# A change to a kernel

A Trainium2 kernel in Tile. Each change is traced through the code before it is run; then its result is given, and at the end why.

## The kernel

This version passes the check below. Parts that the changes do not touch are left out, as marked.

~~~python
import math
from contextlib import ExitStack
import concourse.bass as bass
import concourse.tile as tile
from concourse import mybir
from concourse.bass import ds
from concourse.masks import make_identity
from concourse._compat import with_exitstack
F32 = mybir.dt.float32
BF16 = mybir.dt.bfloat16
I32 = mybir.dt.int32
AF = mybir.ActivationFunctionType
ALU = mybir.AluOpType
AX = mybir.AxisListType
P = 128
CH = 16
ROUND = 16
RING = 64
BINS = 64
NBLK = 512
GT = 4
GL = 2
FAR = float(1 << 21)
NEG = -1e30
HUGE = 3e38
MINIT = -1e25
EPS = 1e-5
XM = 4
MARGIN = 8.0
AHEAD = 2
KEPT = 16
STAGES = 4
SPARE = 1.0
DRIFT = 15.0
XG_US = 2.4
RINGS = (64, 96)
XML = (4, 8)
LAGS = (0.0, 20.0)
XS = (4, 3)
LATE = 130.0
TAB = 512
QUAD = 1.22
GS = 4
RANK = dict(table=0, empty=0, gather=1, attend=1.6, prepare=2, mask=3, typed=3, late=4, query=1, behind=1.2, masks=1.4, early=1.8)
PLAN_US = None
GATHER_US = 1.303
LANES = 8
LANDS_US = 2.8
STORE_US = 8.0
HOP_US = 0.12
class When:
    def __init__(self):
        self.us = None
class Lock:
    def __init__(self):
        self.free, self.queue = 0.0, []
    def take(self):
        w = When()
        if self.free is None:
            self.queue.append(w)
        else:
            w.us, self.free = self.free, None
        return w
    def give(self, us):
        if self.queue:
            self.queue.pop(0).us = us
        else:
            self.free = us
class Work:
    def __init__(self, cols, rows=1.0):
        self.cols, self.rows = 4 * cols, rows
class Issue:
    def __init__(self, us, lands):
        self.us, self.lands = us, lands
class Clock:
    SPAN, RISE, HOLD = 3.413, 0.78, 0.42
    def __init__(self):
        self.window, self.busy, self.full = 0, 0.0, False
# ... lines 79 to 94 left out
    def __init__(self, us=0.0):
        self.free = {e: us for e in ("PE", "DVE", "ACT", "POOL", "SP", "DMA")}
        self.threads, self.born = [], 0
        self.clock = Clock()
        self.lanes, self.lag = [0.0] * LANES, 0.0
        self.spare = 0.0
    def spawn(self, steps, rank, us=0.0):
        self.born += 1
        t = [rank, self.born, us, steps, None]
        self.threads.append(t)
        self.step(t, None)
    def step(self, t, us):
        try:
            t[4] = t[3].send(us)
        except StopIteration:
            self.threads.remove(t)
    def start(self, t):
        engines, took, needs = t[4]
        us = t[2]
# ... lines 114 to 150 left out
def dve_us(n):
    return 0.15 + n / 960
def act_us(n):
    return 0.14 + n / 1200
def slot_profile(n, e, tiles):
    lam = e / n
    p, below, tail = math.exp(-lam), 0.0, []
    for s in range(int(4 * lam) + 64):
        below += p
        tail.append(n * (1.0 - below))
        p *= lam / (s + 1)
    out = []
    for t in range(tiles):
        allowed = max(0.1, t * P - math.sqrt(t * P))
        out.append(max(4, next(s for s, x in enumerate(tail) if x <= allowed)))
    return out
@with_exitstack
def gnn_kernel(ctx: ExitStack, tc: tile.TileContext, x, src, dst, etype, ntype, Wk, Wq, Wv, Wa,
               Watt, Wmsg, pri, skip, ln_g, ln_b, ff_w, ff_b, out):
    nc = tc.nc
    N, D = x.shape
    E = src.shape[0]
    L, NT = Wk.shape[:2]
    H, RT, HS = Watt.shape[1:4]
    NTILE = -(-N // P)
    NP = NTILE * P
    KB = NBLK // P
    BL = -(-E // NBLK)
    EC = KB * BL
    EP = P * EC
    ELAST = E - (P - 1) * EC
    assert D == P and H * HS == P and 0 < ELAST <= EC and NTILE < BINS and GT * P == 512
    ROWS = NP * RT
    ROW = 2 * P
    WIDTH = [ROW + 1, ROW]
    GROUPS = [list(range(a, min(a + GL, NTILE))) for a in range(0, NTILE, GL)]
# ... lines 187 to 191 left out
    WIDE = [list(range(a, min(a + GT, NTILE))) for a in range(0, NTILE, GT)]
    profile = slot_profile(N, E, NTILE)
    offset = [sum(profile[:t]) for t in range(NTILE)]
    SLOTS = sum(profile)
    assert max(profile) + 1 <= RING
    NODST = BINS * P - 1
    dram = ctx.enter_context(tc.tile_pool(name="dram", bufs=1, space=bass.MemoryType.DRAM))
    const = ctx.enter_context(tc.tile_pool(name="const", bufs=1))
    def dtile(name, shape, dt=F32):
        return dram.tile(shape, dt, tag=name, name=name)
# ... lines 202 to 211 left out
    def ctile(name, shape, dt=F32):
        return const.tile(shape, dt, tag=name, name=name)
# ... lines 214 to 216 left out
    nc.vector.memset(eps, EPS)
    def rows_bc(name, ap):
        t = ctile(name, [P, ap.shape[-1]])
        nc.sync.dma_start(out=t, in_=ap[None, :].to_broadcast([P, ap.shape[-1]]))
        return t
# ... lines 222 to 228 left out
    first = early.enter_context(tc.tile_pool(name="first", bufs=1))
    def load_typed(pool, name, w):
        t = pool.tile([P, NT, P], F32, tag=name, name=name)
        nc.sync.dma_start(out=t, in_=w.rearrange("t d o -> d t o"))
        return t
    def load_blocks(pool, name, w):
        t = pool.tile([P, RT, 2 * HS], F32, tag=name, name=name)
        nc.vector.memset(t, 0.0)
        for h in range(H):
            c = h % 2 * HS
            nc.sync.dma_start(out=t[h * HS : (h + 1) * HS, :, c : c + HS], in_=w[h].rearrange("t d o -> d t o"))
        return t
    def load_project(pool, layer):
        wk, wv = load_typed(pool, "wk", Wk[layer]), load_typed(pool, "wv", Wv[layer])
        wq = load_typed(pool, "wq", Wq[layer])
        return wk, wv, wq, *load_relations(pool, layer)
    def load_relations(pool, layer):
        bk, bv = load_blocks(pool, "bk", Watt[layer]), load_blocks(pool, "bv", Wmsg[layer])
        pr = pool.tile([P, RT], F32, tag="pr", name="pr")
        for h in range(H):
            nc.sync.dma_start(out=pr[h * HS : (h + 1) * HS], in_=pri[layer, h][None, :].to_broadcast([HS, RT]))
        nc.vector.tensor_scalar(pr, pr, float(HS) ** -0.5, None, op0=ALU.mult)
        nc.vector.tensor_tensor(bk, bk, pr[:, :, None].to_broadcast(list(bk.shape)), op=ALU.mult)
        return bk, bv
    keep = ExitStack()
    kp = keep.enter_context(tc.tile_pool(name="keep", bufs=1, side="right"))
    bounds = kp.tile([P, KB], F32, tag="bounds", name="bounds")
    prep = ExitStack()
    pp = prep.enter_context(tc.tile_pool(name="prep", bufs=1, side="right"))
    wk, wv = (load_typed(first, n, w[0]) for n, w in (("wk", Wk), ("wv", Wv)))
    init = first.tile([P, 2 * H + P], F32, tag="init", name="init")
# ... lines 260 to 264 left out
    def load_edges():
        landed = []
        for name, ap, fill in (("dst_i", dst, NODST), ("src_i", src, 0), ("typ_i", etype, 0)):
            us = yield "DVE", 1.4, ()
            edges[name] = t = pp.tile([P, EC], I32, tag=name, name=name)
# ... lines 270 to 275 left out
        us = yield "DVE", 0.2, ()
        prior = pp.tile([P, 1], I32, tag="prior")
        nc.vector.memset(prior, -1)
        pad = pp.tile([1, BL], I32, tag="pad")
        nc.vector.memset(pad, 0)
        ones1 = pp.tile([P, 1], F32, tag="ones1")
        nc.vector.memset(ones1, 1.0)
        us = yield "SP", 0.3, [us]
# ... lines 284 to 286 left out
        dst_f = pp.tile([P, EC + 1], F32, tag="dst_f")
# ... lines 288 to 290 left out
        tmp = pp.tile([P, EC], F32, tag="tmp")
        nc.vector.tensor_tensor(tmp, dst_f[:, :EC], dst_f[:, 1:], op=ALU.is_gt)
        us = yield "DVE", 1.8, ()
        bad = pp.tile([P, 1], F32, tag="bad")
        nc.vector.tensor_reduce(bad, tmp, axis=AX.X, op=ALU.add)
        us = yield "PE", Work(1), [us]
        bad_ps = prep_bank()
        nc.tensor.matmul(bad_ps[0:1, 0:1], bad, ones1, start=True, stop=True)
        us = yield "DVE", 0.2, [us]
        edges["flag"] = pp.tile([1, 1], I32, tag="flag", name="flag")
        nc.vector.tensor_copy(edges["flag"], bad_ps[0:1, 0:1])
        flagged.us = us
        yield "SP", 0.4, ()
        nc.sync.dma_start(out=dsort_rows, in_=edges["dst_i"])
        us = yield "DVE", 1.8, [landed[2]]
        edges["comb"] = comb = pp.tile([P, EC], I32, tag="comb", name="comb")
# ... lines 307 to 310 left out
    def run(steps):
        try:
            at = steps.send(None)
            while True:
                at = steps.send((0.0, at[0][0]) if isinstance(at[0], tuple) else 0.0)
        except StopIteration as end:
            return end.value
    def load_group(pool, tag, ap, t0, n, bufs):
        t = pool.tile([P, n, P], F32, tag=f"{tag}{n}", name=tag, bufs=bufs)
        nc.sync.dma_start(out=t, in_=ap[t0 * P : (t0 + n) * P].rearrange("(j p) d -> p j d", p=P))
        return t
    zeros = first.tile([P, GT * P], BF16, tag="zeros", name="zeros")
    nc.vector.memset(zeros, 0.0)
    def transposed(t, rows, n, needs):
        us = yield "PE", Work(n * P), needs
        for j in range(n):
            nc.tensor.transpose(t[:, j * P : (j + 1) * P], rows[:, j], ident)
        return t, us
    def typed(pool, tag, xT, types, M, cols, rows, opens, ends, clear, needs):
        ready, busy = [When() for _ in range(NT)], [When() for _ in range(NT)]
        masks, last = {}, [0.0]
        def mask():
            for t in range(NT):
                us = yield "DVE", dve_us(M), [*needs, busy[t - XM] if t >= XM else 0.0]
                xm = pool.tile([P, M], F32, tag=f"{tag}{M}", name=tag, bufs=XM)
                nc.vector.scalar_tensor_tensor(xm, types[:, :M], float(t), xT[:, :M], op0=ALU.is_equal, op1=ALU.mult)
                masks[t], ready[t].us, last[0] = xm, us, us
        plan.spawn(mask(), RANK["mask"])
        for t in range(NT):
            busy[t].us = yield "PE", Work(M * (len(cols) + len(rows))), [ready[t], clear]
            xm = masks.pop(t)
            if t == 0:
                for a in opens:
                    nc.tensor.matmul(a, zeros[:, :P], zeros[:, : a.shape[-1]], start=True, stop=False)
            todo = [(w, acc[:, :M], None) for w, acc in cols]
            todo += [(w, acc[:, c : c + P], slice(c, c + P)) for w, acc in rows for c in range(0, M, P)]
            for i, (w, to, c) in enumerate(todo):
                last_of = t == NT - 1 and i in ends
                if c is None:
                    nc.tensor.matmul(to, w[:, t], xm, start=False, stop=last_of)
                else:
                    nc.tensor.matmul(to, xm[:, c], w[:, t], start=False, stop=last_of)
        return busy[-1].us, last[0]
    def copied(pool, tag, acc, M, bufs, needs):
        us, e = yield ("ACT", "DVE"), (act_us(M), dve_us(M)), needs
        t = pool.tile([P, M], F32, tag=f"{tag}{M}", name=tag, bufs=bufs)
        if e == "ACT":
            nc.scalar.copy(t, acc[:, :M])
        else:
            nc.vector.tensor_copy(t, acc[:, :M])
        return t, us
    emptied = []
    def table_rows(banks, st, kT, vT, j, bk, bv, needs, free):
        nodes = slice(j * P, (j + 1) * P)
        width = 2 * HS
# ... lines 366 to 368 left out
        rows = P // width
        quad = rows if len(banks) >= rows else 1
        for t0 in range(0, RT, per):
            i = 2 * t0 // RT
            for kv, (cT, blk) in enumerate(((kT, bk), (vT, bv))):
                for g0 in range(0, rows, quad):
                    us = yield "PE", Work(TAB, QUAD if quad > 1 else width / P), [*needs, *emptied[-len(banks):][:quad]]
                    for g in range(g0, g0 + quad):
                        here = slice(g * width, (g + 1) * width)
                        tab = banks[len(emptied) % len(banks)]
                        nc.tensor.matmul(tab, cT[here, nodes], blk[here, t0 : t0 + per].rearrange("p t o -> p (t o)"),
                                         start=True, stop=True)
                        c0 = kv * P + g * width
                        done = When()
                        emptied.append(done)
                        halves[i].append(done)
                        def empty(to=st[i][:, :, c0 : c0 + width], tab=tab, done=done, us=us, i=i):
                            done.us, e = yield ("ACT", "DVE"), (act_us(TAB), dve_us(TAB)), [us, free[i]]
                            (nc.scalar.copy if e == "ACT" else nc.vector.tensor_copy)(
                                to, tab.rearrange("p (t o) -> p t o", o=width))
                        plan.spawn(empty(), RANK["empty"])
        return halves
    xperm_rows = lambda g: xperm[g[0] * P : (g[-1] + 1) * P].rearrange("(j p) d -> p j d", p=P)
    ap = early.enter_context(tc.tile_pool(name="ap", bufs=2))
    ps = early.enter_context(tc.tile_pool(name="ps", bufs=1, space=bass.MemoryType.PSUM))
    NC1 = NTILE + 1
    ov = ctile("ov", [P, NTILE, 2], I32)
    placed, known, searched = When(), When(), When()
    place32 = first.tile([P, NTILE], F32, tag="place32", name="place32")
    kinds_r = first.tile([P, RT], F32, tag="kinds_r", name="kinds_r")
    nc.gpsimd.iota(kinds_r, pattern=[[1, RT]], base=0, channel_multiplier=0, allow_small_or_imprecise_dtypes=True)
    def prep_bank():
        return ps.tile([P, GT * P], F32, tag="pb", name="pb")
    def places(posn, got):
        us = yield "PE", Work(P), [got]
        to = tabs[0]
        nc.tensor.transpose(to[:, :NTILE], posn, ident[:NTILE, :NTILE])
        us = yield "DVE", 0.3, [us]
        nc.vector.tensor_scalar(place32, to[:, :NTILE], float(RT), None, op0=ALU.mult)
        known.us = us
    def prepare():
        stage = ExitStack()
        sp = stage.enter_context(tc.tile_pool(name="search", bufs=2, side="right"))
        yield "POOL", 0.5, ()
        nid = pp.tile([P, NC1], F32, tag="nid")
        nc.gpsimd.iota(nid, pattern=[[1, NC1]], base=0, channel_multiplier=NTILE,
                       allow_small_or_imprecise_dtypes=True)
        yield "DVE", 0.3, ()
        ones_b = pp.tile([P, P], BF16, tag="ones_b")
        nc.vector.memset(ones_b, 1.0)
        blk_ps = prep_bank()
        CB = 5
        for t0 in range(0, NC1, CB):
            n = min(CB, NC1 - t0)
            us = yield "POOL", 1.5, ()
            cols = sp.tile([P, CB, P], F32, tag="cols", name="cols")
            nc.gpsimd.iota(cols, pattern=[[1, CB], [NTILE, P]], base=t0, channel_multiplier=0,
                           allow_small_or_imprecise_dtypes=True)
            for k in range(KB):
                us = yield "DVE", 0.5, [us]
                less = sp.tile([P, CB, P], BF16, tag="less", name="less")
                nc.vector.tensor_scalar(less, cols, bounds[:, k : k + 1], None, op0=ALU.is_gt)
                got = yield "PE", Work(n * 60), [us]
                for t in range(n):
                    c = k * NC1 + t0 + t
                    nc.tensor.matmul(blk_ps[:, c : c + 1], less[:, t], ones_b[:, 0:1], start=True, stop=True)
        us = yield "DVE", 1.0, [got]
        blk = pp.tile([P, NC1], F32, tag="blk")
        nc.vector.tensor_reduce(blk, blk_ps[:, : KB * NC1].rearrange("p (k t) -> p t k", k=KB), axis=AX.X, op=ALU.add)
        nc.vector.tensor_scalar(blk, blk, -1.0, 0.0, op0=ALU.add, op1=ALU.max)
        blk_i = pp.tile([P, NC1], I32, tag="blk_i")
        nc.vector.tensor_copy(blk_i, blk)
        searched.us = us
        begin = pp.tile([P, NC1], F32, tag="begin")
        seen = [us]
        for t0 in range(0, NC1, CB):
            n = min(CB, NC1 - t0)
            us = yield "POOL", n * GATHER_US, [us, *seen[-2:][:1]]
            part = sp.tile([P, CB, BL], I32, tag="part", name="part")
            for t in range(n):
                nc.gpsimd.indirect_dma_start(
                    out=part[:, t], out_offset=None, in_=dsort,
                    in_offset=bass.IndirectOffsetOnAxis(ap=blk_i[:, t0 + t : t0 + t + 1], axis=0),
                    bounds_check=NBLK - 1, oob_is_err=False)
            def count(t0=t0, n=n, part=part):
                yield "DVE", dve_us(n * BL), ()
                lt = sp.tile([P, CB, BL], BF16, tag="lt", name="lt")
                nc.vector.tensor_tensor(lt[:, :n], part[:, :n], nid[:, t0 : t0 + n, None].to_broadcast([P, n, BL]), op=ALU.is_lt)
                us = yield "DVE", dve_us(n * BL), ()
                nc.vector.tensor_reduce(begin[:, t0 : t0 + n], lt[:, :n], axis=AX.X, op=ALU.add)
                seen.append(us)
            if t0:
                yield "DVE", 0.0, [landed]
# ... lines 462 to 465 left out
        yield "DVE", 0.3, ()
        nc.vector.scalar_tensor_tensor(begin, blk, float(BL), begin, op0=ALU.mult, op1=ALU.add)
        stage.close()
        sp = stage.enter_context(tc.tile_pool(name="order", bufs=1, side="right"))
        yield "SP", 1.6, ()
        nt_i = pp.tile([P, NTILE], I32, tag="nt_i")
# ... lines 472 to 477 left out
        us = yield "DVE", 0.6, ()
        mine = pp.tile([P, NTILE, 4], F32, tag="mine")
        deg = pp.tile([P, NTILE], F32, tag="deg")
        nc.vector.tensor_sub(deg, begin[:, 1:], begin[:, :NTILE])
        us = yield "DVE", 0.2, ()
        bin_ = pp.tile([P, NTILE], F32, tag="bin_")
        nc.vector.tensor_scalar(bin_, deg, float(BINS - 1), -1.0, op0=ALU.min, op1=ALU.mult)
        got = yield "POOL", 2.0, ()
        bins = pp.tile([P, BINS], F32, tag="bins")
        nc.gpsimd.iota(bins, pattern=[[1, BINS]], base=1 - BINS, channel_multiplier=0,
                       allow_small_or_imprecise_dtypes=True)
        lanes = pp.tile([P, P], F32, tag="lanes")
        nc.gpsimd.iota(lanes, pattern=[[1, P]], base=0, channel_multiplier=0, allow_small_or_imprecise_dtypes=True)
        lane = pp.tile([P, 1], F32, tag="lane")
        nc.gpsimd.iota(lane, pattern=[[1, 1]], base=0, channel_multiplier=1, allow_small_or_imprecise_dtypes=True)
        BT = BINS * NTILE
        yield "DVE", dve_us(BT), [got]
        hot = sp.tile([P, BINS, NTILE], BF16, tag="hot", name="hot")
        nc.vector.tensor_tensor(hot, bin_[:, None, :].to_broadcast([P, BINS, NTILE]),
                                bins[:, :, None].to_broadcast([P, BINS, NTILE]), op=ALU.is_equal)
        us = yield "DVE", 0.3, ()
        upper = pp.tile([P, P], BF16, tag="upper")
        nc.vector.tensor_scalar(upper, lanes, lane, -1.0, op0=ALU.is_gt, op1=ALU.add)
        total = sp.tile([P, BT], F32, tag="total")
        ahead = sp.tile([P, BT], F32, tag="ahead")
        hot_f = hot.rearrange("p b t -> p (b t)")
        counted = us
        for lhs, to in ((ones_b, total), (upper, ahead)):
            for c0 in range(0, BT, 448):
                us = yield "PE", Work(112), [counted]
                n_ps = tabs[c0 // 448 % len(tabs)]
                nc.tensor.matmul(n_ps[:, :448], lhs, hot_f[:, c0 : c0 + 448], start=True, stop=True)
                us = yield "ACT", act_us(448), [us]
                nc.scalar.copy(to[:, c0 : c0 + 448], n_ps[:, :448])
        yield "DVE", 2 * dve_us(BT), [us]
        upto = total
        nc.vector.tensor_tensor_scan(upto, total, total, 0.0, op0=ALU.add, op1=ALU.max)
# ... lines 515 to 518 left out
        us = yield "DVE", dve_us(BT), ()
        pos_f = pp.tile([P, NTILE], F32, tag="pos_f")
        nc.vector.tensor_reduce(pos_f, upto.rearrange("p (b t) -> p t b", b=BINS), axis=AX.X, op=ALU.add)
        yield "SP", 0.4, [us]
        nc.sync.dma_start(out=posd.rearrange("(p t) c -> p (t c)", t=NTILE), in_=pos_f)
        got = yield "SP", 0.4, ()
        posn = pp.tile([NTILE, P], F32, tag="posn")
        nc.sync.dma_start(out=posn, in_=posd.rearrange("(t p) c -> t (p c)", p=P))
        plan.spawn(places(posn, got + 5.0), RANK["prepare"])
        us = yield "DVE", 1.0, ()
        pos = pp.tile([P, NTILE], I32, tag="pos")
# ... lines 530 to 534 left out
        place = pp.tile([P, 2, NTILE], F32, tag="place")
        place_i = pp.tile([P, 2, NTILE], I32, tag="place_i")
        nc.vector.tensor_scalar(place_i[:, 0], pos, P - 1, None, op0=ALU.bitwise_and)
        nc.vector.tensor_scalar(place_i[:, 1], pos, P.bit_length() - 1, None, op0=ALU.logical_shift_right)
        us = yield "DVE", 1.0, ()
        nc.vector.tensor_copy(place, place_i)
        rec_ps, spent = prep_bank(), [us]
        tiles4 = sp.tile([P, NTILE, 4], F32, tag="tiles4")
        nc.vector.tensor_copy(tiles4, lanes[:, :NTILE, None].to_broadcast([P, NTILE, 4]))
        for t in range(NTILE):
            us = yield "DVE", dve_us(P) + dve_us(4 * NTILE), spent[-3:][:1]
            here = sp.tile([P, P], F32, tag="here", name="here", bufs=3)
            nc.vector.tensor_scalar(here, lanes, place[:, 0, t : t + 1], None, op0=ALU.is_equal)
            what = sp.tile([P, NTILE, 4], F32, tag="what", name="what", bufs=3)
            nc.vector.scalar_tensor_tensor(what, tiles4, place[:, 1, t : t + 1],
                                           mine[:, t : t + 1].to_broadcast([P, NTILE, 4]), op0=ALU.is_equal, op1=ALU.mult)
            us = yield "PE", Work(4 * NTILE), [us]
            spent.append(us)
            nc.tensor.matmul(rec_ps[:, : 4 * NTILE], here, what.rearrange("p t c -> p (t c)"),
                             start=(t == 0), stop=(t == NTILE - 1))
        us = yield "DVE", dve_us(4 * NTILE), [us]
        nc.vector.tensor_copy(rec.rearrange("p t c -> p (t c)"), rec_ps[:, : 4 * NTILE])
        placed.us = us
        stage.close()
        sq = stage.enter_context(tc.tile_pool(name="slots", bufs=1, side="right"))
        us = yield "DVE", 0.3, [us]
        deg_p = sq.tile([P, NTILE], F32, tag="deg_p")
        nc.vector.tensor_copy(deg_p, rec[:, :, 1])
        ty = sq.tile([P, NTILE], F32, tag="ty")
        nc.vector.tensor_copy(ty, rec[:, :, 3])
        yield "DVE", 1.7, ()
        nc.vector.memset(idx_all, 0)
        got = yield "POOL", 0.5, [us]
        slot = sq.tile([P, RING], F32, tag="slot")
        nc.gpsimd.iota(slot, pattern=[[1, RING]], base=0, channel_multiplier=0, allow_small_or_imprecise_dtypes=True)
        for g in WIDE:
            n = len(g)
            xg = sq.tile([P, GT, P], F32, tag="xg", name="xg", bufs=2)
            if g[-1] == NTILE - 1:
                yield "DVE", 0.5, ()
                nc.vector.memset(xg, 0.0)
            for j, t in enumerate(g):
                us = yield "POOL", XG_US, ()
                nc.gpsimd.indirect_dma_start(
                    out=xg[:, j], out_offset=None, in_=x,
                    in_offset=bass.IndirectOffsetOnAxis(ap=rec[:, t, 2:3], axis=0),
                    bounds_check=N - 1, oob_is_err=False)
            yield "SP", 0.4, [us + 2.5 + DRIFT]
            nc.sync.dma_start(out=xperm_rows(g), in_=xg[:, :n])
        empty = sq.tile([P, SLOTS], F32, tag="empty")
        for t in range(NTILE):
            span = slice(offset[t], offset[t] + profile[t])
            us = yield "POOL", GATHER_US, ()
            nc.gpsimd.indirect_dma_start(
                out=idx_all[:, span], out_offset=None, in_=csort,
                in_offset=bass.IndirectOffsetOnAxis(ap=rec[:, t, 0:1], axis=1),
                bounds_check=EP - 1, oob_is_err=False)
            yield "DVE", 0.2, [got]
            nc.vector.tensor_scalar(empty[:, span], slot[:, : profile[t]], deg_p[:, t : t + 1], None, op0=ALU.is_ge)
        yield "DVE", dve_us(SLOTS), ()
# ... lines 595 to 597 left out
        many = sq.tile([P, NTILE], F32, tag="many")
# ... lines 599 to 602 left out
        us = yield "DVE", 0.8, ()
# ... lines 604 to 606 left out
        more = sq.tile([P, NTILE], BF16, tag="more")
        nc.vector.tensor_scalar(more, ov[:, :, 1], 0.0, None, op0=ALU.is_gt)
        ends = sq.tile([1, 2, NTILE], F32, tag="ends")
        nc.vector.tensor_scalar(ends[:, 0], slot[0:1, :NTILE], -1.0, float(NTILE), op0=ALU.mult, op1=ALU.add)
        nc.vector.tensor_scalar(ends[:, 1], slot[0:1, :NTILE], 1.0, None, op0=ALU.add)
        most = sq.tile([P, 1], F32, tag="most")
        nc.vector.tensor_reduce(most, ov[:, :, 1], axis=AX.X, op=ALU.max)
        us = yield "PE", Work(P), [us]
# ... lines 615 to 618 left out
        any_ = sq.tile([1, NTILE], F32, tag="any_")
        nc.vector.tensor_scalar(any_, most_ps[0:1, P : P + NTILE], 0.0, None, op0=ALU.is_gt)
        nc.vector.tensor_tensor(ends, ends, any_[:, None, :].to_broadcast([1, 2, NTILE]), op=ALU.mult)
        span1 = sq.tile([1, 2], F32, tag="span1")
# ... lines 623 to 625 left out
        top1 = sq.tile([1, 1], F32, tag="top1")
# ... lines 627 to 630 left out
        for g in WIDE:
            n = len(g)
            us = yield "DVE", dve_us(n * P), ()
            diag = sq.tile([P, GT, P], BF16, tag="diag", name="diag", bufs=2)
# ... lines 635 to 641 left out
            row = sq.tile([1, GT * P], F32, tag="row", name="row", bufs=2)
# ... lines 643 to 646 left out
        kinds = sq.tile([P, NT], F32, tag="kinds")
        nc.gpsimd.iota(kinds, pattern=[[1, NT]], base=0, channel_multiplier=0, allow_small_or_imprecise_dtypes=True)
        one_of = sq.tile([P, NTILE, NT], F32, tag="one_of")
        us = yield "DVE", dve_us(NTILE * NT), ()
        nc.vector.tensor_tensor(one_of, ty[:, :, None].to_broadcast([P, NTILE, NT]),
                                kinds[:, None, :].to_broadcast([P, NTILE, NT]), op=ALU.is_equal)
        for i in range(L):
            us = yield "SP", 0.4, ()
            sk = sq.tile([P, NT], F32, tag="sk", name=f"sk{i}")
            nc.sync.dma_start(out=sk, in_=skip[i][None, :].to_broadcast([P, NT]))
            us = yield "DVE", 2 * dve_us(NTILE * NT), [us + 3.0]
            pick = sq.tile([P, NTILE, NT], F32, tag="pick", name=f"pick{i}")
# ... lines 659 to 669 left out
    def apart(s, group):
        kept = [on_pool[0]] if on_pool[0] is not None else []
        tc.declare_no_dep(s.ins, group=group, keep=kept, reason="every node has rows of its own")
        tc.add_to_no_dep_group(group, s.ins)
        on_pool[0] = s.ins
    sts = [first.tile([P, RT // 2, ROW + 1], F32, tag=f"st{c}", name=f"st{c}") for c in range(STAGES)]
    made = [When() for _ in GROUPS]
    used = [When() for _ in GROUPS]
    columns = [None] * len(GROUPS)
    HALF = GL * P
    def bank(pool, name):
        return pool.tile([P, GT * P], F32, tag=name, name=name)
    tabs, kv, xb = [bank(ps, f"tab{i}") for i in range(5)], bank(ps, "kv"), bank(ps, "xb")
    def load_nodes(n0, n):
        t = ap.tile([P, GL, P], F32, tag="rows", name="rows", bufs=3)
        full = min(n, (N - n0) // P)
        if full < n:
            nc.vector.memset(t, 0.0)
        if full:
            nc.sync.dma_start(out=t[:, :full], in_=x[n0 : n0 + full * P].rearrange("(j p) d -> p j d", p=P))
        if full < n:
            left = N - n0 - full * P
            nc.sync.dma_start(out=t[:left, full], in_=x[n0 + full * P : N])
        return t
    read = []
    def first_typed(part):
        for i in part:
            if i == AHEAD:
                yield "SP", 0.0, [searched]
            g = GROUPS[i]
            n0, n = g[0] * P, len(g)
            M = n * P
            got = yield "SP", 0.9, read[-3:][:1] if i > 2 else ()
            rows = load_nodes(n0, n)
            ti = ap.tile([P, HALF], I32, tag="types_i", name="types_i")
            valid = min(M, N - n0)
            if valid < M:
                nc.vector.memset(ti, -1)
            nc.sync.dma_start(out=ti[:, :valid], in_=ntype[n0 : n0 + valid][None, :].to_broadcast([P, valid]))
            plan.spawn(one_typed(i, rows, ti, got + 3.0), RANK["typed"])
            read.append(masked_at[i])
    masked_at = [When() for _ in GROUPS]
    def one_typed(i, rows, ti, got):
        g = GROUPS[i]
        n = len(g)
        M = n * P
        us = yield "DVE", dve_us(M), [got] + ([masked_at[i - 2]] if i > 1 else [])
        tf = ap.tile([P, HALF], F32, tag="types", name="types")
        nc.vector.tensor_copy(tf[:, :M], ti[:, :M])
        xT, us = yield from transposed(xb, rows, n, [got] + ([masked_at[i - 1]] if i else []))
        end, masked_at[i].us = yield from typed(
            ap, "xm", xT, tf, M, [(wk, kv[:, :HALF]), (wv, kv[:, HALF:])], [], [kv], (1,),
            made[i - 1] if i else 0.0, [us])
        if i >= KEPT:
            yield "SP", 0.0, [used[i - KEPT]]
        kT, ks = yield from copied(ap, "kT", kv[:, :HALF], M, KEPT, [end])
        vT, vs = yield from copied(ap, "vT", kv[:, HALF:], M, KEPT, [end])
        columns[i] = kT, vT
        made[i].us = max(ks, vs)
    free, relations = [0.0] * STAGES, []
    def relation_blocks():
        us = yield "SP", 17.0, ()
        relations.extend(load_relations(first, 0))
        yield "DVE", 3.5, [us + 3.0]
    def numbered(st, c, t, needs):
        us = yield "DVE", 0.2, needs
        nc.vector.tensor_scalar(st[:, :, ROW], kinds_r[:, c * RT // 2 :][:, : RT // 2], place32[:, t : t + 1], None, op0=ALU.add)
        return us
    def first_tables(part):
        yield "SP", 0.0, [known]
        bk, bv = relations
        for i in part:
            g = GROUPS[i]
            yield "SP", 0.0, [made[i]]
            kT, vT = columns[i]
            for j, t in enumerate(g):
                dest = tables[0][t * P * RT : (t + 1) * P * RT].rearrange("(p t) c -> p t c", t=RT)
                use = [(2 * t + c) % STAGES for c in range(2)]
                halves = yield from table_rows(tabs, [sts[u] for u in use], kT, vT, j, bk, bv, [made[i]],
                                               [free[u] for u in use])
                for c, u in enumerate(use):
                    us = yield from numbered(sts[u], c, t, [free[u]])
                    halves[c].append(us)
                    free[u] = When()
                    plan.spawn(send(dest, c, sts[u], halves[c], free[u]), 0)
            used[i].us = plan.free["PE"]
    def send(dest, c, st, filled, done):
        us = yield "SP", 0.8, filled
        for s0 in (0, RT // 4):
            nc.sync.dma_start(out=dest[:, c * RT // 2 + s0 :][:, : RT // 4], in_=st[:, s0 : s0 + RT // 4])
        done.us = (yield "DMA", 5.4, [us]) + 2.0
    def first_states():
        for state in states:
            yield "SP", 5.5, [placed]
            nc.sync.dma_start(
                out=state.rearrange("(t p) c -> p t c", p=P),
                in_=init[:, None, :].to_broadcast([P, NTILE, 2 * H + P]),
            )
    plan = Plan()
    with tc.manual_schedule():
        plan.spawn(first_typed(range(AHEAD)), RANK["typed"])
        plan.spawn(load_edges(), RANK["prepare"], 1.0)
        plan.spawn(relation_blocks(), RANK["late"], 25.0)
        plan.run()
    unsorted = nc.values_load(edges["flag"][0:1, 0:1], min_val=0, max_val=E)
    with tc.If(unsorted > 0):
        sort_edges(tc, ident, edges["dst_i"], edges["comb"], dsort, csort, EC, NTILE, N, EP, tabs, sts[0])
        nc.sync.dma_start(out=edges["dst_i"], in_=dsort_rows)
    nc.vector.tensor_copy(bounds, edges["dst_i"].rearrange("p (k b) -> p k b", k=KB)[:, :, 0])
    prep.close()
    pp = keep.enter_context(tc.tile_pool(name="prep2", bufs=1, side="right"))
    with tc.manual_schedule():
        plan.spawn(first_typed(range(AHEAD, len(GROUPS))), RANK["typed"])
        plan.spawn(first_tables(range(len(GROUPS))), RANK["table"])
        plan.spawn(prepare(), RANK["prepare"], flagged.us + 6.0)
        plan.spawn(first_states(), RANK["late"])
# ... lines 786 to 788 left out
    ps = ctx.enter_context(tc.tile_pool(name="psl", bufs=1, space=bass.MemoryType.PSUM))
    tabs, ak, av = [bank(ps, f"tab{i}") for i in range(4)], bank(ps, "ak"), bank(ps, "av")
    xb, sb = bank(ps, "xb"), bank(ps, "sb")
    QC = GT * P - P
    g_bc = [rows_bc(f"g{i}", ln_g[i]) for i in range(L)]
# ... lines 794 to 796 left out
    nc.sync.dma_start(out=fw, in_=ff_w)
    low = ctile("low", [P, NTILE, 2], I32)
    bp = ctx.enter_context(tc.tile_pool(name="bp", bufs=2))
    NG = len(LAST)
    wqs = []
    group_of = {t: i for i, g in enumerate(LAST) for t in g}
    def gather(layer, ring, idx, s, place):
        nc.gpsimd.indirect_dma_start(
            out=ring[:, place], out_offset=None, in_=tables[layer],
            in_offset=bass.IndirectOffsetOnAxis(ap=idx[:, s : s + 1], axis=0),
            bounds_check=ROWS - 1, oob_is_err=False)
    def heads(t):
        return t.rearrange("p (h d) -> p h d", h=H)
    def attend(ring, pieces, pen, n, q, before, acc, landed, free, needs, read, after=None):
        got = yield "SP", 0.4, ()
        state = bp.tile([P, 2 * H + P], F32, tag="state", name="state")
        nc.sync.dma_start(out=state, in_=before)
        got += 2.5
        s0, sc = 0, None
        for r in pieces:
            m = r.stop - r.start
            kk = ring[:, r, :P]
            if after is not None:
                done = yield "ACT", act_us(m), landed[s0 : s0 + m]
                nc.scalar.copy(after[:, s0 : s0 + m], ring[:, r, ROW])
            us = yield "DVE", dve_us(m * P), [*landed[s0 : s0 + m], *needs]
            if sc is None:
                sc = sb[:, : (n + 1) * H].rearrange("p (s h) -> p s h", h=H)
            nc.vector.tensor_tensor(kk, kk, q[:, None, :].to_broadcast([P, m, P]), op=ALU.mult)
# ... lines 826 to 828 left out
        read.us = us
        yield "DVE", 3 * dve_us(n * H) + 0.2, [got]
        nc.vector.tensor_tensor(sc[:, :n], sc[:, :n], pen[:, :n, None].to_broadcast([P, n, H]), op=ALU.min)
        nc.vector.tensor_copy(sc[:, n], state[:, :H])
        top = bp.tile([P, H], F32, tag="top", name="top")
        nc.vector.tensor_reduce(top, sc.rearrange("p s h -> p h s"), axis=AX.X, op=ALU.max)
        us = yield "DVE", dve_us(n * H), ()
# ... lines 836 to 839 left out
        den = bp.tile([P, H], F32, tag="den", name="den")
        nc.vector.tensor_reduce(den, sc[:, :n].rearrange("p s h -> p h s"), axis=AX.X, op=ALU.add)
        nc.vector.tensor_tensor(state[:, H : 2 * H], state[:, H : 2 * H], sc[:, n], op=ALU.mult)
        nc.vector.tensor_tensor(den, den, state[:, H : 2 * H], op=ALU.add)
        nc.vector.tensor_tensor(heads(acc), heads(state[:, 2 * H :]),
                                sc[:, n, :, None].to_broadcast([P, H, HS]), op=ALU.mult)
        add = bp.tile([P, P], F32, tag="add", name="add", bufs=1)
        s0 = 0
        for r in pieces:
# ... lines 849 to 857 left out
            yield "DVE", dve_us(P), ()
            nc.vector.tensor_tensor(acc, acc, add, op=ALU.add)
            s0 += m
        return top, den
    def query_rows(fp, layer, n0, q):
        xo = fp.tile([P, GT, P], F32, tag="xs", name="xs", bufs=XS[layer])
        nc.sync.dma_start(out=xo[:, 0], in_=(hid if layer else xperm)[ds(n0, P)])
        kinds = fp.tile([P, GT * P], F32, tag="types", name="types", bufs=XS[layer])
        nc.sync.dma_start(out=kinds[:, :P], in_=tyrow[ds(n0, P)][None, :].to_broadcast([P, P]))
        nc.tensor.transpose(xb[:, :P], xo[:, 0], ident)
        for t in range(NT):
            xm = fp.tile([P, GT * P], F32, tag="xm", name="xm", bufs=XML[layer])
            nc.vector.scalar_tensor_tensor(xm[:, :P], kinds[:, :P], float(t), xb[:, :P], op0=ALU.is_equal, op1=ALU.mult)
            nc.tensor.matmul(av[:, :P], wqs[layer][:, t], xm[:, :P], start=(t == 0), stop=(t == NT - 1))
        qT = fp.tile([P, GT * P], F32, tag="yT", name="yT", bufs=1 + layer)
# ... lines 873 to 875 left out
    def attend_over(fp, layer, ring):
        rounds = nc.values_load(n_over[0:1, 0:1], min_val=0, max_val=E // ROUND + 1)
        nc.vector.tensor_copy(low, ov)
        with tc.For_i(0, rounds, 1):
# ... lines 880 to 882 left out
            with tc.For_i(begin, end, P) as n0:
                n0 = nc.s_assert_within(n0, 0, NP - P)
                lo = bp.tile([P, 2], I32, tag="lo", name="lo")
                nc.sync.dma_start(out=lo, in_=over[ds(n0, P)])
                wi = bp.tile([P, ROUND], I32, tag="wi", name="wi")
# ... lines 888 to 891 left out
                lo_f = bp.tile([P, 1], F32, tag="lo_f", name="lo_f")
                nc.vector.tensor_copy(lo_f, lo[:, 1:2])
                no = bp.tile([P, ROUND], F32, tag="no", name="no")
# ... lines 895 to 897 left out
                limit = bp.tile([P, ROUND], F32, tag="limit", name="limit")
                nc.vector.tensor_scalar(limit, no, -HUGE, HUGE, op0=ALU.mult, op1=ALU.add)
                nc.vector.scalar_tensor_tensor(no, no, NEG, limit, op0=ALU.mult, op1=ALU.add)
                q = bp.tile([P, P], F32, tag="qs", name="qs", bufs=1)
                query_rows(fp, layer, n0, q)
                if layer:
                    node = bp.tile([P, ROUND], I32, tag="node", name="node")
                    nc.vector.tensor_scalar(node, wi, RT.bit_length() - 1, None, op0=ALU.logical_shift_right)
                    nc.vector.tensor_scalar(wi, wi, RT - 1, None, op0=ALU.bitwise_and)
                    at = bp.tile([P, ROUND], F32, tag="at", name="at")
# ... lines 908 to 915 left out
                after = bp.tile([P, 2 * H + P], F32, tag="after", name="after", bufs=1)
# ... lines 917 to 923 left out
    def typed_cols(fp, xm_bufs, xT, types, M, maps, needs, rank="masks"):
        ready, busy = [When() for _ in range(NT)], [When() for _ in range(NT)]
        masks = {}
        def mask():
            for t in range(NT):
                us = yield "DVE", dve_us(M), [*needs, busy[t - xm_bufs] if t >= xm_bufs else 0.0]
                xm = fp.tile([P, GT * P], F32, tag="xm", name="xm", bufs=xm_bufs)
                nc.vector.scalar_tensor_tensor(xm[:, :M], types[:, :M], float(t), xT[:, :M], op0=ALU.is_equal, op1=ALU.mult)
                masks[t], ready[t].us = xm, us
# ... lines 933 to 939 left out
    def copied4(fp, tag, acc, M, needs, bufs=1):
        us, e = yield ("ACT", "DVE"), (act_us(M), dve_us(M)), needs
        t = fp.tile([P, GT * P], F32, tag=tag, name=tag, bufs=bufs)
        if e == "ACT":
            nc.scalar.copy(t[:, :M], acc[:, :M])
        else:
            nc.vector.tensor_copy(t[:, :M], acc[:, :M])
        return t, us
    def turned(t, cT, n, needs):
        us = yield "PE", Work(n * P), needs
        for j in range(n):
            nc.tensor.transpose(t[:, j * P : (j + 1) * P], cT[:, j * P : (j + 1) * P], ident)
        return us
    def norm(fp, h, n, bufs=1):
        us = yield "DVE", n * 0.55, ()
        mv = fp.tile([P, GT, 2], F32, tag="mv", name="mv", bufs=bufs)
        for j in range(n):
            bst = fp.tile([P, 6], F32, tag="bst", name="bst", bufs=2)
            nc.vector.bn_stats(bst, h[:, j])
            nc.vector.bn_aggr(mv[:, j], bst)
        us = yield "ACT", 1.6, [us]
        rs = fp.tile([P, GT], F32, tag="rs", name="rs", bufs=bufs)
        nc.scalar.activation(rs[:, :n], mv[:, :n, 1], AF.Sqrt, bias=eps)
        us = yield "DVE", 0.2 + n * dve_us(P), [us]
# ... lines 964 to 967 left out
    def load4(fp, tag, ap, t0, n, bufs):
        t = fp.tile([P, GT, P], F32, tag=tag, name=tag, bufs=bufs)
        nc.sync.dma_start(out=t[:, :n], in_=ap[t0 * P : (t0 + n) * P].rearrange("(j p) d -> p j d", p=P))
        return t
    def behind(fp, layer, i, hag, fetched, needs, weights, wa, at):
        g = LAST[i]
        t0, n = g[0], len(g)
        M = n * P
        lane = lanes[layer * (1 + i % 2)] if layer or i + 1 < NG else lanes[4]
        xb, acc, lock = lane
        turn = lock.take()
        xs, types, got = fetched
        xT, us = yield from transposed(xb, hag, n, [*needs, turn])
        at["hag"][i].us = us
        held = lane is lanes[4]
        us = yield from typed_cols(fp, XML[layer], xT, types, M, [(wa, acc)], [us, got] + ([at["kv"].take()] if held else []))
        yT, us = yield from copied4(fp, "yT", acc, M, [us], 1 + layer)
        if held:
            at["kv"].give(us)
        us = yield from turned(xb, yT, n, [us])
        y3 = xb.rearrange("p (j m) -> p j m", j=GT)[:, :n]
        us = yield "ACT", act_us(M) + 1.28, [us] + ([at["h"][i - 1 - layer]] if i > layer else [])
        h = fp.tile([P, GT, P], F32, tag="h", name="h", bufs=1 + layer)[:, :n]
        nc.scalar.activation(h, y3, AF.Tanh, scale=0.5)
        us = yield "DVE", dve_us(M), [us]
# ... lines 993 to 1001 left out
        us = yield "DVE", dve_us(M), ()
# ... lines 1003 to 1007 left out
    def project(fp, i, h, types, weights, lane, needs, at):
        g = LAST[i]
        t0, n = g[0], len(g)
        M = n * P
        wk, wv, wq, bk, bv = weights
        xb, _, lock = lane
# ... lines 1014 to 1016 left out
        xT, us = yield from transposed(xb, h, n, needs)
        at["h"][i].us = us + 2.0
        end = yield from typed_cols(fp, XML[0], xT, types, M, [(wk, ak), (wv, av)], [us, turn])
# ... lines 1020 to 1023 left out
        kT, ks = yield from copied4(fp, "kT", ak, M, [end])
        vT, vs = yield from copied4(fp, "vT", av, M, [end])
        plan.spawn(next_tables(i, kT, vT, bk, bv, max(ks, vs), at), RANK["table"])
        us = max(ks, vs)
# ... lines 1028 to 1037 left out
        lock.give(us)
    def next_tables(i, kT, vT, bk, bv, us, at):
        turn = locks["s"].take()
        for j, t in enumerate(LAST[i]):
            free, at["st"] = at["st"], [When(), When()]
            halves = yield from table_rows(tabs, at["rows"], kT, vT, j, bk, bv, [us, turn], free)
            for c in range(2):
                plan.spawn(store(t, c, at["rows"][c], halves[c], at["st"][c], at), RANK["table"])
        at["read"][i].us = plan.free["PE"]
        locks["s"].give(plan.free["PE"])
    def store(t, c, rows, filled, done, at):
        us = yield "SP", 0.8, filled
        dest = tables[1][t * P * RT : (t + 1) * P * RT].rearrange("(p t) c -> p t c", t=RT)
        nc.sync.dma_start(out=dest[:, c * RT // 2 :][:, : RT // 2], in_=rows)
        done.us = at["dma"] = max(us, at["dma"]) + 7.5
    def head(fp, i, h, lane, needs, at):
        xb, acc, lock = lane
        g = LAST[i]
        t0, n = g[0], len(g)
        M = n * P
        xT, us = yield from transposed(xb, h, n, needs)
        at["h"][i].us = at["ty"][i].us = us
        oT, us = yield from copied4(fp, "kT", xT, M, [us], 2)
        us = yield "PE", Work(M), [us] + ([at["z"][i - 2]] if i > 1 else [])
        for j in range(n):
            nc.tensor.matmul(acc[:, j * P : (j + 1) * P], oT[:, j * P : (j + 1) * P], fw, start=True, stop=True)
        got = yield "SP", 0.4, [at["out"][i - 4]] if i > 3 else ()
        res = load4(fp, "res", xperm, t0, n, 4)
        us = yield "DVE", dve_us(M), [us] + ([at["out"][i - 4]] if i > 3 else [])
        o = fp.tile([P, GT, P], F32, tag="o", name="o", bufs=4)[:, :n]
# ... lines 1068 to 1073 left out
        us = yield from norm(fp, o, n, 2)
        us = max(us + 1.3, min(us + LATE, at["end"]))
# ... lines 1076 to 1081 left out
        at["out"][i].us = us + 2.5
    def queries(rows, j, t, read, to, ready):
        us = yield "ACT", act_us(P), [rows[1], read]
        q = sb[:, QC:] if (profile[t] + 1) * H <= QC else ak[:, :P]
        nc.scalar.copy(q, rows[0][:, j])
        to[t] = q
        ready.us = us
    def cut(size):
        pieces = []
        for t in range(NTILE):
            a, b, mine_ = offset[t], offset[t] + profile[t], []
            while a < b:
                m = min(b - a, CH, size - a % size)
                mine_.append(slice(a % size, a % size + m))
                a += m
            pieces.append(mine_)
        return pieces
    def gathers(layer, ring, size, landed, freed):
        for s in range(SLOTS):
            us = yield "POOL", Issue(GATHER_US, LANDS_US), [freed[s - size]] if s >= size else []
            gather(layer, ring, idx_all, s, s % size)
            on_pool[0] = None
            landed[s].us = us + 2.5
        plan.lag = 0.0
    def attends(fp, layer, ring, pieces, st, weights, wa, landed, freed):
        at = {c: [When() for _ in LAST] for c in ("hag", "h", "read", "out", "z", "ty")}
# ... lines 1108 to 1110 left out
        rows, past = {}, [When() for _ in range(NTILE)]
        freed_to = [0]
        def free(m, us):
            for s in range(freed_to[0], freed_to[0] + m):
                freed[s].us = us
            freed_to[0] += m
        asked, inputs = [When() for _ in LAST], {}
        def load_inputs(i):
            g = LAST[i]
            got = yield "SP", 0.9, [at["ty"][i - XS[layer]]] if i >= XS[layer] else ()
            xs = load4(fp, "xs", hid if layer else xperm, g[0], len(g), XS[layer])
            types = fp.tile([P, GT * P], F32, tag="types", name="types", bufs=XS[layer])
            nc.sync.dma_start(out=types[:, : len(g) * P],
                              in_=tyrow[ds(g[0] * P, len(g) * P)][None, :].to_broadcast([P, len(g) * P]))
            inputs[i] = xs, types, got + 3.0
        def first_rows(i):
# ... lines 1127 to 1136 left out
            q = fp.tile([P, GT, P], F32, tag="qr", name="qr", bufs=2)
# ... lines 1138 to 1142 left out
        def early_rows():
            xb, acc, _ = lanes[3]
            free, sent = [0.0, 0.0], [0.0, 0.0]
            for i, g in list(enumerate(LAST))[2:]:
# ... lines 1147 to 1149 left out
                types = fp.tile([P, GT * P], F32, tag="tq", name="tq", bufs=2)
# ... lines 1151 to 1163 left out
        def load_rows(i):
            us = yield "SP", 0.4 * layer, [asked[i]] if not layer or i > 1 else ()
            if layer:
                rows[i] = load4(fp, "qr", qrows, LAST[i][0], len(LAST[i]), 2), us + 3.0
        def ask(t):
            i = group_of[t]
            plan.spawn(queries(rows[i], t - LAST[i][0], t,
                               (read[t - 1] if (profile[t - 1] + 1) * H <= QC else past[t - 1]) if t else 0.0,
                               qs, ready[t]), RANK["query"], plan.free["DVE"])
# ... lines 1173 to 1179 left out
        for i, g in enumerate(LAST):
# ... lines 1181 to 1183 left out
            hag = fp.tile([P, GT, P], F32, tag="hag", name="hag", bufs=3)
# ... lines 1185 to 1206 left out
    for layer in range(L):
        last = layer == L - 1
        with tc.tile_pool(name=f"wp{layer}", bufs=1) as wp, tc.tile_pool(name=f"fp{layer}", bufs=1) as fp, \
                tc.tile_pool(name=f"ring{layer}", bufs=1, side="right") as rp:
# ... lines 1211 to 1214 left out
            ring = rp.tile([P, size, WIDTH[layer]], F32, tag="ring", name="ring")
# ... lines 1216 to 1219 left out
            st = None if last else [wp.tile([P, RT // 2, ROW], F32, tag=f"st{c}", name=f"st{c}") for c in range(2)]
# ... lines 1221 to 1227 left out
def sort_edges(tc, ident, dst_i, comb, dsort, csort, EC, NTILE, N, EP, banks, room):
    nc = tc.nc
    with tc.tile_pool(name="cnt", bufs=1, side="right") as cp:
        psums = dict(t_ps=banks[0][:, :P], s_ps=banks[1][:, :NTILE], d_ps=banks[2][:, :P], n_ps=banks[3][:, :NTILE])
        flat, parts = room.rearrange("p t c -> p (t c)"), {}
        def tl(name, cols, dt=F32):
            if dt is not F32:
                return cp.tile([P, cols], dt, tag=name, name=name)
            if name not in parts:
                c0 = sum(t.shape[-1] for t in parts.values())
                parts[name] = flat[:, c0 : c0 + cols]
            return parts[name]
# ... lines 1240 to 1242 left out
        part = tl("part", 1)
        nc.gpsimd.iota(part, pattern=[[1, 1]], base=0, channel_multiplier=1,
                       allow_small_or_imprecise_dtypes=True)
        lower = tl("lower", P)
        nc.vector.tensor_scalar(lower, lanes, part, None, op0=ALU.is_lt)
        upper = tl("upper", P)
        nc.vector.tensor_scalar(upper, lanes, part, None, op0=ALU.is_gt)
# ... lines 1250 to 1254 left out
        def split(c):
# ... lines 1256 to 1271 left out
            return d_f, oh_lo, oh_hi
        def look_up(oh_lo, oh_hi, values, to):
            t_ps = psums["t_ps"]
            nc.tensor.transpose(t_ps, oh_lo, ident)
            oh_t = tl("oh_t", P)
            nc.vector.tensor_copy(oh_t, t_ps)
            s_ps = psums["s_ps"]
            nc.tensor.matmul(s_ps, oh_t, values, start=True, stop=True)
            picked = tl("picked", NTILE)
            nc.vector.tensor_tensor(picked, s_ps, oh_hi, op=ALU.mult)
            nc.vector.tensor_reduce(to, picked, axis=AX.X, op=ALU.add)
# ... lines 1283 to 1325 left out
_INS = ["x", "src", "dst", "edge_type_32", "node_type_16", "L0_gnn_Wk", "L0_gnn_Wq", "L0_gnn_Wv", "L0_gnn_Wa",
        "L0_gnn_Watt", "L0_gnn_Wmsg", "L0_gnn_pri", "L0_gnn_skip", "L0_gnn_ln_g", "L0_gnn_ln_b", "L0_gnn_ff_w",
        "L0_gnn_ff_b"]
def kernel(**inputs):
# ... lines 1330 to 1336 left out
    for name in _INS:
        a = _np.ascontiguousarray(inputs[name])
        arrays[f"in_{name}_dram"] = a
        args.append(nc.dram_tensor(f"in_{name}_dram", a.shape, _mybir.dt.from_np(a.dtype), kind="ExternalInput").ap())
    args.append(nc.dram_tensor("out_0_dram", inputs["x"].shape, F32, kind="ExternalOutput").ap())
# ... lines 1342 to 1346 left out
~~~

## The check

Each version is built for the chip and then run in the instruction-level simulator with its race detector on. The run must end, and the outputs must be finite and agree with the reference within bounds. A version can fail by a data race, a semaphore race, a deadlock, NaN or inf, wrong values, a read of memory that it has not written, or a refusal by the build. The simulator fills memory that was never written with NaN and refuses most reads of bytes that still belong to an earlier tile. Tile gives a tile its slot at its first write; tiles of one tag take their slots in the order in which the code first writes them, while other ready work may be reordered; a deadlock over slots is found when the kernel is built.

## Change 1, to the kernel above

~~~diff
--- before.py
+++ after.py
@@ -505,7 +505,7 @@
         for lhs, to in ((ones_b, total), (upper, ahead)):
             for c0 in range(0, BT, 448):
                 us = yield "PE", Work(112), [counted]
-                n_ps = tabs[c0 // 448 % len(tabs)]
+                n_ps = tabs[c0 // 448 % 3]
                 nc.tensor.matmul(n_ps[:, :448], lhs, hot_f[:, c0 : c0 + 448], start=True, stop=True)
                 us = yield "ACT", act_us(448), [us]
                 nc.scalar.copy(to[:, c0 : c0 + 448], n_ps[:, :448])
@@ -709,6 +709,7 @@
             plan.spawn(one_typed(i, rows, ti, got + 3.0), RANK["typed"])
             read.append(masked_at[i])
     masked_at = [When() for _ in GROUPS]
+    users = [[], []]
     def one_typed(i, rows, ti, got):
         g = GROUPS[i]
         n = len(g)
@@ -716,14 +717,18 @@
         us = yield "DVE", dve_us(M), [got] + ([masked_at[i - 2]] if i > 1 else [])
         tf = ap.tile([P, HALF], F32, tag="types", name="types")
         nc.vector.tensor_copy(tf[:, :M], ti[:, :M])
-        xT, us = yield from transposed(xb, rows, n, [got] + ([masked_at[i - 1]] if i else []))
+        spare = int(known.us is None and i >= AHEAD and i % 2)
+        to, acc = (tabs[4], tabs[3]) if spare else (xb, kv)
+        before = users[spare][-1:]
+        users[spare].append(i)
+        xT, us = yield from transposed(to, rows, n, [got] + [masked_at[k] for k in before])
         end, masked_at[i].us = yield from typed(
-            ap, "xm", xT, tf, M, [(wk, kv[:, :HALF]), (wv, kv[:, HALF:])], [], [kv], (1,),
-            made[i - 1] if i else 0.0, [us])
+            ap, "xm", xT, tf, M, [(wk, acc[:, :HALF]), (wv, acc[:, HALF:])], [], [acc], (1,),
+            made[before[0]] if before else 0.0, [us])
         if i >= KEPT:
             yield "SP", 0.0, [used[i - KEPT]]
-        kT, ks = yield from copied(ap, "kT", kv[:, :HALF], M, KEPT, [end])
-        vT, vs = yield from copied(ap, "vT", kv[:, HALF:], M, KEPT, [end])
+        kT, ks = yield from copied(ap, "kT", acc[:, :HALF], M, KEPT, [end])
+        vT, vs = yield from copied(ap, "vT", acc[:, HALF:], M, KEPT, [end])
         columns[i] = kT, vT
         made[i].us = max(ks, vs)
     free, relations = [0.0] * STAGES, []
@@ -737,6 +742,7 @@
         return us
     def first_tables(part):
         yield "SP", 0.0, [known]
+        yield "SP", 0.0, [made[k] for k in users[1][-1:]]
         bk, bv = relations
         for i in part:
             g = GROUPS[i]
~~~

### Trace

1. The diff in order.
   - Histogram: `n_ps = tabs[c0 // 448 % 3]` restricts the count matmuls to PSUM banks tab0 to tab2.
   - `users = [[], []]`: Python lists of groups per lane; no memory.
   - `one_typed`: odd groups from `AHEAD` on, while `known.us is None`, take `tabs[4]` for the transpose and `tabs[3]` for the accumulators. The rest keep `xb` and `kv`. The waits on group i-1 become waits on the lane's previous group.
   - The copies to tags `kT256` and `vT256` read `acc`.
   - `first_tables`: a planner wait on `made` of the last spare-lane group.

2. Shapes and legality. `bank` builds each tab as `[P, GT * P]` F32, which is 2048 bytes, one whole bank, like `kv` and `xb`. HALF is 256, so `acc[:, :HALF]` and `acc[:, HALF:]` fill it. `opens=[acc]` is a zero matmul with `start=True` over 512 columns; both halves then use `start=False`. The Trainium skill's PSUM page says a `first_mm` write clears the bits of the whole bank in the quadrants written. The only bank cleared here is the lane's own, and its 512 columns are all opened at once. No group in the other lane shares that bank. No new tile is allocated, so no space is added.

3. Do the histogram and the spare lane meet in a bank? The histogram indices for c0 = 0, 448, 896, 1344 are 0, 1, 2, 0, never 3 or 4. `places` uses `tabs[0]`. Reuse of tab0 at the fourth trip has to follow the ACT copy of the first. The plan yields ACT before the next PE step, and Tile tracks the read before the write. Closed by the `% 3`.

4. `sort_edges` uses banks 0 to 3, but runs between the two `manual_schedule` blocks. Of the typed groups, only those of `first_typed(range(AHEAD))` run before it, i = 0 and 1, and `i >= AHEAD` keeps those in lane 0. Lane 1 begins at i = 3. No overlap in program order.

5. Lane handover. i = 2: spare 0, `before = [1]`, and its transpose waits for `masked_at[1]`. i = 3: spare 1, `before = []`, no wait, clear 0.0; tab3 and tab4 have no earlier live value. i = 4: before [2]. i = 5: before [3], so the transposes into tab4 wait for `masked_at[3]` and the zero matmul waits for `made[3]`. `before` is read and the list appended with no yield between, so two groups cannot both claim one predecessor.

6. After `known`: suppose i = 7 was the last spare group and i = 9 arrives later. It sees `known.us` set, takes lane 0 and appends to `users[0]`; `before` is whatever group last used lane 0. Its wait covers `xb` and `kv`. Correct.

7. Can `table_rows` overwrite tab3 or tab4 while lane 1 is live? `first_tables` evaluates `users[1][-1:]` only after `known`, and from then on no group can join lane 1. `made` of the last implies `made` of the earlier ones, because each group's first matmul waits for its predecessor's `made`. tab4 is read only by masks, and the matmuls behind `made` need all of them. So the table matmuls are emitted after both copies. Tile's tracking supplies the hardware waits, and the SBUF copies no longer touch the bank.

8. Is there a ring through KEPT? A lane-1 group with i >= 16 would wait for `used[i - KEPT]`, set by `first_tables`, which would wait for that group's `made`. The first such odd group is 17. Does 17 claim lane 1 before `known`? Its claim follows the DVE step that waits for `masked_at[15]`. `sts` and `tab.rearrange` fix RT/2 = 512/(2*HS), and the input names suggest RT 32 and NT 16. Each group then costs the PE 16 * 256 * 2 columns, times 4 for F32: 32768 cycles, about 13.7 us at 2.4 GHz.

9. Groups 2 to 15 start after `searched` (the AHEAD wait), so nearly 14 groups stand before that claim, about 180 us of PE time. From `searched` to `known` there are NC1 gathers at 1.303 us (83 us for NC1 = 64, the largest that NTILE < BINS allows). Then come counts, about 18 histogram matmuls with copies, scans of 4032 columns and a DRAM round trip of positions, some 60 to 70 us more. `known` comes first by some tens of microseconds. The margin is estimated rather than proved, since the planner's `start` is partly left out and N is not printed.

10. Group 16 in lane 0 may wait for `used[0]`, but the wait added to `first_tables` is only for lane 1, whose last member is then at most 15. That group needs nothing from `used`. No ring there.

11. Tag `xm256` has XM = 4 slots, now shared by two lanes. Each `mask` waits only for its own `busy[t - XM]`. Up to four masks of each lane can be pending, so with four slots held the DVE write of a fifth must wait for the matmuls of one of those four. Can that close a ring? Suppose lane 0's next group C has masks 0 to 3 written while its matmul 0 waits for `made` of its predecessor. A lane-1 mask written later needs C0's slot. If its matmul were fixed ahead of C0's on the PE, the PE would wait for the mask, the mask for C0's release, and C0 for the PE.

12. Is that order fixed? C0's matmul needs only the predecessor's copies, so no data dependence forms a ring. The predecessor's copies take under 1 us, and a lane-1 matmul takes 0.85 us, so about one lane-1 matmul fits into the gap and its mask tends to be older than C0. The ring needs several to pass. A scheduler that may reorder other ready work can also run C0 first. It remains possible, not shown; `start` is partly left out.

13. Other tags. `types` has 2 slots and the write waits for `masked_at[i - 2]`; `rows` has 3 and waits for `masked_at[i - 3]`. `types_i` has 2, released by the cast into `tf`. `kT256` and `vT256` have 16; lanes may swap neighbours in write order, but before `used[0]` at most 16 groups copy. Values are bound by `columns[i]`, so a swap of slots does not mix groups.

14. Races between engines: the ACT or DVE copy out of tab3 and the next zero matmul share a bank, which the Trainium skill calls a collision if unordered. Tile serialises same-bank pairs, and the program order is copy then matmul by `made[before[0]]`. While lane 1 is live the histogram touches other banks.

15. Forecast: the values stay right, because each bank has one user at a time in program order. The riskiest new access is the table matmul into tab3 and tab4, closed by `yield "SP", 0.0, [made[k] for k in users[1][-1:]]`. The remaining danger is deadlock, through the shared four mask slots or a group 17 claimed early; neither follows from the printed lines. A pass is the likelier result.

Verdict before the run: it passes the check (chance of passing: 62 in 100).

### Result

The version deadlocked.

~~~text
DeadlockException: Deadlock detected!
Tile xm_1311 (needed by I-1312, InstTensorScalarPtr from kernel.py::336) is waiting for a slot of tag 'xm256' of pool 'ap' (bufs=4); all of that tag's slots are held by xm_1294, xm_1296, xm_1299, xm_1306.
If the tiles on a line above must be live at the same time, raise bufs= for their tag or give some of them another tag.
  line 1348, in kernel: with _tile.TileContext(nc) as tc:
~~~

## Trying a fix

Step 11 of the trace found this fault: two lanes share the four slots of `xm256`, while each `mask` waits only for its own group's `busy[t - XM]`. The held tiles xm_1294, xm_1296, xm_1299 and xm_1306 fill `bufs=4`, leaving no slot for xm_1311, needed by I-1312.

~~~diff
--- before.py
+++ after.py
@@ -327,11 +327,12 @@
             nc.tensor.transpose(t[:, j * P : (j + 1) * P], rows[:, j], ident)
         return t, us
-    def typed(pool, tag, xT, types, M, cols, rows, opens, ends, clear, needs):
+    def typed(pool, tag, xT, types, M, cols, rows, opens, ends, clear, needs, turns, bufs):
         ready, busy = [When() for _ in range(NT)], [When() for _ in range(NT)]
         masks, last = {}, [0.0]
         def mask():
             for t in range(NT):
-                us = yield "DVE", dve_us(M), [*needs, busy[t - XM] if t >= XM else 0.0]
-                xm = pool.tile([P, M], F32, tag=f"{tag}{M}", name=tag, bufs=XM)
+                us = yield "DVE", dve_us(M), [*needs, turns[-bufs] if len(turns) >= bufs else 0.0]
+                turns.append(busy[t])
+                xm = pool.tile([P, M], F32, tag=f"{tag}{M}", name=tag, bufs=bufs)
                 nc.vector.scalar_tensor_tensor(xm, types[:, :M], float(t), xT[:, :M], op0=ALU.is_equal, op1=ALU.mult)
                 masks[t], ready[t].us, last[0] = xm, us, us
@@ -700,5 +701,5 @@
             n0, n = g[0] * P, len(g)
             M = n * P
-            got = yield "SP", 0.9, read[-3:][:1] if i > 2 else ()
+            got = yield "SP", 0.9, [*(read[-3:][:1] if i > 2 else ()), *([cast_at[i - 2]] if i > 1 else ())]
             rows = load_nodes(n0, n)
             ti = ap.tile([P, HALF], I32, tag="types_i", name="types_i")
@@ -711,4 +712,6 @@
     masked_at = [When() for _ in GROUPS]
     users = [[], []]
+    turns_of = [[], []]
+    cast_at = [When() for _ in GROUPS]
     def one_typed(i, rows, ti, got):
         g = GROUPS[i]
@@ -718,4 +721,5 @@
         tf = ap.tile([P, HALF], F32, tag="types", name="types")
         nc.vector.tensor_copy(tf[:, :M], ti[:, :M])
+        cast_at[i].us = us
         spare = int(known.us is None and i >= AHEAD and i % 2)
         to, acc = (tabs[4], tabs[3]) if spare else (xb, kv)
@@ -724,6 +728,6 @@
         xT, us = yield from transposed(to, rows, n, [got] + [masked_at[k] for k in before])
         end, masked_at[i].us = yield from typed(
-            ap, "xm", xT, tf, M, [(wk, acc[:, :HALF]), (wv, acc[:, HALF:])], [], [acc], (1,),
-            made[before[0]] if before else 0.0, [us])
+            ap, ("xm", "xo")[spare], xT, tf, M, [(wk, acc[:, :HALF]), (wv, acc[:, HALF:])], [], [acc], (1,),
+            made[before[0]] if before else 0.0, [us], turns_of[spare], XM // 2)
         if i >= KEPT:
             yield "SP", 0.0, [used[i - KEPT]]
~~~

Each lane gets its own mask tag of two slots. A mask is emitted only after the matmuls of the mask two before it in that lane, across groups too, so a slot is always released earlier in the code. Total mask space is unchanged. `cast_at[i - 2]` likewise guards the two slots of `types_i`. Remaining risks are a late claim by group 17, another slot tag and a race or space limit in left-out lines; a pass is likelier. Chance of passing: 73 in 100.

The patched version passed the check.

The pass confirms, without a run on a chip, that separate tags with waits carried across groups in a lane cure the deadlock for the check. Both spare banks stay in use; each lane now looks two masks ahead, where a group had `XM`, 4. "Total mask space is unchanged" holds for full groups; a last group of one tile would need less. The `cast_at` wait was not tested alone, so its need is not proven.

## Why change 1 failed

The rule is the message's: a tile waits until a slot of its tag is released, and under the planned order nothing that the release needs may stand behind the request. The message names the tag and the tiles, not their lanes or the instruction that closed the ring, and the planner's `start` is partly left out, so the exact order is inferred. Before the change one lane protected the `mask()` lines: `made[i - 1]` and `masked_at[i - 1]` made groups take and release masks in one order, so a wait on `busy[t - XM]`, local to one call, was enough.

On a chip. The build stops while the instructions are being ordered, so no program exists and nothing reaches a chip.

The trace in hindsight. Step 11 found the shared tag and asked the right question; step 12 let it go. It assumed "C0's matmul needs only the predecessor's copies, so no data dependence forms a ring". `copied` yields `("ACT", "DVE")`, so such a copy can itself lie on DVE behind the blocked mask. In the single lane, the fifth mask waits for `busy[0]`, which comes after `clear`, so the copies are planned first. Across lanes no wait of the failing version's printed lines does this.

Step 12 also hoped that "A scheduler that may reorder other ready work can also run C0 first", although the work stands under `tc.manual_schedule()`, whose name suggests that the planner's order is kept, and the build ended in deadlock. Its estimate of about one matmul per gap bounds nothing. "The ring needs several to pass" is false as well: with C0 to C3 in the four slots, one mask of the other lane queued on DVE ahead of such a copy is enough. What was missing was a planned wait, or a tag for each lane, that keeps the pending masks within the slots; the patched version has both.

Step 15 repeated the error by ranking the pass higher. Its second danger, group 17 claiming the spare lane early, did not show: the patched version keeps that lane and passes with these inputs, though the margin stays an estimate.

To carry over. When a change lets two callers of a helper run interleaved, count the slots of each tag they now share against the sum of what their per-call waits allow. Where the sum is larger, check that nothing which one caller's release needs, copies queued on the same engine included, can stand behind the other caller's slot request. A planned wait can ensure that, or a tag of its own for each caller.
